# A change to a kernel

A Trainium2 kernel in Tile for eight cores. Each change is traced through the code before it is run; then its result is given, and at the end why.

## The reference

~~~python
import numpy as np
import jax
import jax.numpy as jnp
def _softmax(x, axis=-1):
    return jax.nn.softmax(x, axis=axis)
def _gelu(x):
    return jax.nn.gelu(x, approximate=True)
def _silu(x):
    return jax.nn.silu(x)
def _sigmoid(x):
    return jax.nn.sigmoid(x)
def _layernorm(x, axis=-1, eps=1e-05):
    m = jnp.mean(x, axis=axis, keepdims=True)
    v = jnp.var(x, axis=axis, keepdims=True)
    return (x - m) / jnp.sqrt(v + eps)
def _scatter_add(tgt, idx, src, axis=0):
    return tgt.at[idx].add(src)
def _segment_sum(src, seg, n):
    return jax.ops.segment_sum(src, seg, n)
kernel_name = 'mk_sandwich_d1_jaxref_r8_681cf9'
def setup_float32(seed: int=0):
    np.random.seed(seed)
    _w = jnp.asarray
    def _L0_attn_setup():
        import jax, jax.numpy as jnp
        import numpy as np
        H = 16
        NB = 64
        NH = 6
        key = jax.random.key(0)
        k = jax.random.split(key, 6)
        E = 128
        B, S = (2, 256)
        return {'x': jax.random.normal(k[0], (B, S, E), jnp.float32), 'Wq': jax.random.normal(k[1], (E, E), jnp.float32) * E ** (-0.5), 'bq': jax.random.normal(k[2], (E,), jnp.float32) * 0.02, 'Wv': jax.random.normal(k[3], (E, E), jnp.float32) * E ** (-0.5), 'bv': jax.random.normal(k[4], (E,), jnp.float32) * 0.02, 'hyperplanes': jax.random.normal(k[5], (E // H + 1, NH), jnp.float32)}
    _L0_attn_in = _L0_attn_setup()
    def _L0_ffn_setup():
        import jax, jax.numpy as jnp
        import numpy as np
        D_IN, D_HID = (128, 512)
        def _ternary(key, shape):
            return jax.random.randint(key, shape, -1, 2).astype(jnp.float32)
        def _tlin(x, w, s):
            return jnp.einsum('bsi,oi->bso', x, w) * s
        key = jax.random.key(0)
        ks = jax.random.split(key, 12)
        inv = lambda fan: 1.0 / np.sqrt(fan).astype(np.float32)
        return {'x': jax.random.normal(ks[0], (4, 256, D_IN), dtype=jnp.float32), 'w1_w': _ternary(ks[1], (D_HID, D_IN)), 'w1_s': jax.random.uniform(ks[2], (D_HID,), dtype=jnp.float32) * inv(D_IN), 'w2_w': _ternary(ks[3], (D_HID, D_IN)), 'w2_s': jax.random.uniform(ks[4], (D_HID,), dtype=jnp.float32) * inv(D_IN), 'h1_w': _ternary(ks[5], (D_HID, D_HID)), 'h1_s': jax.random.uniform(ks[6], (D_HID,), dtype=jnp.float32) * inv(D_HID), 'h2_w': _ternary(ks[7], (D_HID, D_HID)), 'h2_s': jax.random.uniform(ks[8], (D_HID,), dtype=jnp.float32) * inv(D_HID), 'w3_w': _ternary(ks[9], (D_IN, D_HID)), 'w3_s': jax.random.uniform(ks[10], (D_IN,), dtype=jnp.float32) * inv(D_HID)}
    _L0_ffn_in = _L0_ffn_setup()
    _d = {'L0_attn_x': _L0_attn_in['x'], 'L0_attn_Wq': _L0_attn_in['Wq'], 'L0_attn_bq': _L0_attn_in['bq'], 'L0_attn_Wv': _L0_attn_in['Wv'], 'L0_attn_bv': _L0_attn_in['bv'], 'L0_attn_hyperplanes': _L0_attn_in['hyperplanes'], 'L0_ffn_w1_w': _L0_ffn_in['w1_w'], 'L0_ffn_w1_s': _L0_ffn_in['w1_s'], 'L0_ffn_w2_w': _L0_ffn_in['w2_w'], 'L0_ffn_w2_s': _L0_ffn_in['w2_s'], 'L0_ffn_h1_w': _L0_ffn_in['h1_w'], 'L0_ffn_h1_s': _L0_ffn_in['h1_s'], 'L0_ffn_h2_w': _L0_ffn_in['h2_w'], 'L0_ffn_h2_s': _L0_ffn_in['h2_s'], 'L0_ffn_w3_w': _L0_ffn_in['w3_w'], 'L0_ffn_w3_s': _L0_ffn_in['w3_s']}
    _x0 = _d['L0_attn_x']
    _d['L0_attn_x'] = jax.random.normal(jax.random.fold_in(jax.random.key(0), 1), (16, 512, 128), dtype=_x0.dtype)
    del _x0
    return _d
def reference_float32(L0_attn_x, L0_attn_Wq, L0_attn_bq, L0_attn_Wv, L0_attn_bv, L0_attn_hyperplanes, L0_ffn_w1_w, L0_ffn_w1_s, L0_ffn_w2_w, L0_ffn_w2_s, L0_ffn_h1_w, L0_ffn_h1_s, L0_ffn_h2_w, L0_ffn_h2_s, L0_ffn_w3_w, L0_ffn_w3_s):
    def _L0_attn_ref(x, Wq, bq, Wv, bv, hyperplanes):
        import jax, jax.numpy as jnp
        import numpy as np
        H = 16
        NB = 64
        NH = 6
        B, S, E = x.shape
        Dh = E // H
        q = (x @ Wq.T + bq).reshape(B, S, H, Dh)
        v = (x @ Wv.T + bv).reshape(B, S, H, Dh)
        qa = jnp.concatenate([q, jnp.ones((B, S, H, 1), q.dtype)], axis=-1)
        proj = jnp.einsum('bshe,en->bshn', qa, hyperplanes)
        bits = (proj >= 0).astype(jnp.int32)
        buckets = jnp.einsum('bshn,n->bsh', bits, 2 ** jnp.arange(NH, dtype=jnp.int32))
        b_hs = buckets.transpose(0, 2, 1)
        q = q.transpose(0, 2, 1, 3)
        v = v.transpose(0, 2, 1, 3)
        scores = jnp.einsum('bhsd,bhtd->bhst', q, q) / jnp.sqrt(jnp.float32(E))
        same = (b_hs[:, :, :, None] == b_hs[:, :, None, :]).astype(scores.dtype)
        coeff = NB - 2 + same
        attn = jax.nn.softmax(scores * coeff, axis=-1)
        out = jnp.einsum('bhst,bhtd->bhsd', attn, v)
        return out.transpose(0, 2, 1, 3).reshape(B, S, E)
    def _L0_ffn_ref(x, w1_w, w1_s, w2_w, w2_s, h1_w, h1_s, h2_w, h2_s, w3_w, w3_s):
        import jax, jax.numpy as jnp
        import numpy as np
        D_IN, D_HID = (128, 512)
        def _ternary(key, shape):
            return jax.random.randint(key, shape, -1, 2).astype(jnp.float32)
        def _tlin(x, w, s):
            return jnp.einsum('bsi,oi->bso', x, w) * s
        h = jax.nn.silu(_tlin(x, w1_w, w1_s)) * _tlin(x, w2_w, w2_s)
        h = jax.nn.gelu(_tlin(h, h1_w, h1_s), approximate=False)
        h = jax.nn.gelu(_tlin(h, h2_w, h2_s), approximate=False)
        return _tlin(h, w3_w, w3_s)
    x = L0_attn_x
    x = x + _layernorm(_L0_attn_ref(_layernorm(x, axis=-1), L0_attn_Wq, L0_attn_bq, L0_attn_Wv, L0_attn_bv, L0_attn_hyperplanes), axis=-1)
    x = x + _layernorm(_L0_ffn_ref(_layernorm(x, axis=-1), L0_ffn_w1_w, L0_ffn_w1_s, L0_ffn_w2_w, L0_ffn_w2_s, L0_ffn_h1_w, L0_ffn_h1_s, L0_ffn_h2_w, L0_ffn_h2_s, L0_ffn_w3_w, L0_ffn_w3_s), axis=-1)
    return x
_drawn_inputs = setup_float32
def setup_float32(seed=0):
    import zlib
    import numpy as np
    out = dict(_drawn_inputs(seed))
    spreads = {}
    factors = {'L0_attn_bv': 3.199}
    for name, (base, spread) in spreads.items():
        noise = np.random.default_rng([zlib.crc32(name.encode()), seed]).standard_normal(out[name].shape)
        drawn = base * np.exp(spread * noise) if base else spread * noise
        out[name] = jnp.asarray(drawn.astype(out[name].dtype))
    for name, factor in factors.items():
        out[name] = (out[name] * factor).astype(out[name].dtype)
    return out
def setup_inputs():
    return {k: jnp.asarray(v).astype(jnp.bfloat16) for k, v in setup_float32(0).items()}
def reference(**inputs):
    out = reference_float32(**{k: v.astype(jnp.float32) for k, v in inputs.items()})
    return jax.tree.map(lambda v: v.astype(jnp.bfloat16), out)
~~~

## The kernel

This version passes the check below.

~~~python
import math
from concourse import mybir
import concourse.bass as bass
ALU = mybir.AluOpType
AF = mybir.ActivationFunctionType
AX = mybir.AxisListType
BF = mybir.dt.bfloat16
F32 = mybir.dt.float32
NB_ = 2
NT = 4
NH = 16
EPS = 1e-5
REC_LO, REC_HI = 1e-31, 1e31
BETA = math.sqrt(62.0 / math.sqrt(128.0))
def input_shard_spec():
    return {"L0_attn_x": (("core_a", "core_b", "hbm"), None, None)}
def kernel(tc, ins, outs):
    nc = tc.nc
    x_in = ins["L0_attn_x"]
    out = outs[0]
    from contextlib import ExitStack
    with ExitStack() as st:
        cp = st.enter_context(tc.sbuf_pool(name="const", bufs=1))
        wp = st.enter_context(tc.sbuf_pool(name="work", bufs=2))
        pp = st.enter_context(tc.psum_pool(name="ps", bufs=1))
        dp = st.enter_context(tc.tile_pool(name="dram", bufs=1, space=bass.MemoryType.DRAM))
        def psS(dt=F32):
            return pp.tile([128, 512 if dt == F32 else 1024], dt, name="s", bufs=7)
        def psM(dt=F32):
            return pp.tile([128, 512 if dt == F32 else 1024], dt, name="m", bufs=1)
        nc.scalar.preload_act_table_set("natural_log_exp_and_others")
        x_sb = cp.tile([128, NB_, NT, 128], BF, name="x_sb")
        wqv = cp.tile([128, 2, 128], BF, name="wqv")
        nc.sync.dma_start(out=x_sb[:, 0], in_=x_in[0, :, :].rearrange("(p i) e -> p i e", i=NT))
        nc.scalar.dma_start(out=wqv[:, 0], in_=ins["L0_attn_Wq"][:, :])
        nc.sync.dma_start(out=wqv[:, 1], in_=ins["L0_attn_Wv"][:, :])
        hyp = cp.tile([9, 6], BF, name="hyp")
        bqc = cp.tile([128, 1], BF, name="bqc")
        bvB = cp.tile([128, 128], BF, name="bvB")
        nc.scalar.dma_start(out=hyp[:], in_=ins["L0_attn_hyperplanes"][:, :])
        nc.sync.dma_start(out=bqc[:], in_=ins["L0_attn_bq"][:].unsqueeze(1))
        nc.sync.dma_start(out=x_sb[:, 1], in_=x_in[1, :, :].rearrange("(p i) e -> p i e", i=NT))
        nc.sync.dma_start(out=bvB[:], in_=ins["L0_attn_bv"][:].partition_broadcast(128))
        ident = cp.tile([128, 128], BF, name="ident")
        nc.gpsimd.memset(ident[:], 0.0)
        nc.gpsimd.affine_select(out=ident[:], in_=ident[:], compare_op=ALU.not_equal, fill=1.0, base=0,
                                pattern=[[-1, 128]], channel_multiplier=1)
        id4 = ident[:].rearrange("p (r k) -> p r k", r=4)
        idg = ident[:].rearrange("p (d g r) -> p g r d", g=4, r=4)
        ones = cp.tile([128, 128], BF, name="ones")
        nc.vector.memset(ones[:], 1.0)
        x_w = cp.tile([128, 512], BF, name="x_w")
        nc.vector.memset(x_w[:], 0.0)
        cst = cp.tile([128, 8], F32, name="cst")
        for col, val in ((0, EPS), (1, math.log(BETA)), (2, 0.0), (3, -0.5)):
            nc.vector.memset(cst[:, col:col + 1], val)
        cmat = cp.tile([128, 128], BF, name="cmat")
        nc.vector.tensor_scalar(cmat[:], ident[:], -1.0 / 128.0, None, ALU.add)
        SelL = cp.tile([128, 2, 4, 4, 32], BF, name="SelL")
        SelR = cp.tile([128, 2, 4, 4, 32], BF, name="SelR")
        selm = cp.tile([16, 4, 4, 32], BF, name="selm")
        w6 = cp.tile([128, 6], BF, name="w6")
        Vp = cp.tile([128, NB_ * NT, NH, 32], BF, name="Vp")
        bm = cp.tile([128, 16], BF, name="bm")
        HB = cp.tile([128, 16, 6], BF, name="HB")
        pw = cp.tile([96, 16], BF, name="pw")
        thr = cp.tile([96, 1], F32, name="thr")
        bq = cp.tile([128, 1], F32, name="bq")
        lones = cp.tile([128, 1], F32, name="lones")
        mk8 = cp.tile([8, 4], BF, name="mk8")
        hmask = cp.tile([128, 1], F32, name="hmask")
        selbv = cp.tile([128, 4, 4, 9], BF, name="selbv")
        wh = cp.tile([128, 256], BF, name="wh")
        wl = cp.tile([128, 128], BF, name="wl")
        rep8 = cp.tile([8, 8, 16], BF, name="rep8")
        perm = cp.tile([128, 8, 16], BF, name="perm")
        hrep = cp.tile([9, 16, 6], BF, name="hrep")
        O = cp.tile([128, NB_ * NT, 128], F32, name="O")
        x1 = cp.tile([128, NB_ * NT, 128], F32, name="x1")
        rec_all = cp.tile([128, NB_ * NT, 16], F32, name="rec_all")
        flag = cp.tile([1, 1], mybir.dt.int32, name="flag")
        def consts_0():
            nc.vector.tensor_scalar(cmat[:], ident[:], -1.0 / 128.0, None, ALU.add)
            with nc.allow_low_precision(reason="one nonzero term"):
                nc.vector.tensor_reduce(out=bm[:], in_=ident[:].rearrange("p (d h) -> p h d", d=8), axis=AX.X, op=ALU.add)
            nc.vector.tensor_reduce(out=lones[:], in_=id4[:, :, 24:25], axis=AX.XY, op=ALU.add)
            nc.vector.tensor_reduce(out=hmask[:], in_=id4[:, :, 0:8], axis=AX.XY, op=ALU.add)
            nc.vector.tensor_scalar(hmask[:], hmask[:], 1.0 / 62.0, None, ALU.mult)
            nc.vector.tensor_tensor(mk8[:], ident[0:8, 0:4], ident[0:8, 4:8], ALU.add)
            nc.vector.tensor_copy(perm[:], ident[:].rearrange("p (h d) -> p d h", d=8))
            nc.vector.tensor_copy(rep8[:], ident[0:8, 0:8].unsqueeze(2).to_broadcast([8, 8, 16]))
            for n in range(6):
                nc.vector.memset(w6[:, n:n + 1], float(2 ** n))
            nc.gpsimd.memset(SelL[:], 0.0)
            pwt = cp.tile([96, 16, 6], BF, name="pwt")
            nc.gpsimd.tensor_tensor(pwt[:], ident[0:96, 0:96].rearrange("p (h n) -> p h n", n=6),
                                    w6[0:96].unsqueeze(1).to_broadcast([96, 16, 6]), ALU.mult)
            for c in (0, 1):
                nc.gpsimd.tensor_copy(SelL[:, 0, :, :, 8 * c:8 * c + 8], idg)
            nc.gpsimd.tensor_copy(SelL[:, 1, :, :, 16:24], idg)
            nc.gpsimd.memset(SelR[:], 0.0)
            for c in (0, 2):
                nc.gpsimd.tensor_copy(SelR[:, 0, :, :, 8 * c:8 * c + 8], idg)
            nc.gpsimd.tensor_copy(SelR[:, 1, :, :, 8:16], idg)
            nc.gpsimd.memset(selm[:], 0.0)
            nc.gpsimd.tensor_copy(selm[:, :, :, 24], ident[0:16, 0:16].rearrange("p (g r) -> p g r", g=4))
            nc.gpsimd.memset(one_row[:], 1.0)
            init_ones(0)
            init_ones(1)
            nc.gpsimd.memset(Vp[:, 0:NT], 0.0)
            nc.gpsimd.memset(Vp[:, 0:NT, :, 8:9], 1.0)
            return pwt
        def warm(n):
            ps = psM()
            for _ in range(n):
                nc.tensor.matmul(ps[:], lhsT=ones[:], rhs=x_w[:], start=True, stop=True)
        def consts_w():
            tp = psS(BF)
            for j in range(2):
                nc.tensor.transpose(tp[:, 128 * j:128 * j + 128], wqv[:, j], ident[:])
            wT = wp.tile([128, 256], BF, name="wT", bufs=1)
            nc.scalar.copy(wT[:, 0:128].rearrange("p (d h) -> p d h", d=8), tp[:, 0:128].rearrange("p (h d) -> p d h", d=8))
            nc.vector.tensor_copy(wT[:, 128:256], tp[:, 128:256])
            yield
            ps = psS()
            nc.tensor.matmul(ps[:, 0:256], lhsT=cmat[:], rhs=wT[:], start=True, stop=True)
            nc.scalar.copy(wh[:], ps[:, 0:256])
            yield
            nc.vector.tensor_tensor(wl[:], ps[:, 0:128], wh[:, 0:128], ALU.subtract)
        def consts_a():
            nc.vector.tensor_copy(hrep[:], hyp[:].unsqueeze(1).to_broadcast([9, 16, 6]))
            ps = psS()
            nc.tensor.matmul(ps[:, 0:6], lhsT=rep8[:].rearrange("p d h -> p (d h)"), rhs=hyp[0:8, :],
                             start=True, stop=True, skip_group_check=True)
            nc.tensor.matmul(ps[0:96, 6:7], lhsT=hrep[:].rearrange("p h n -> p (h n)"), rhs=ident[0:9, 8:9],
                             start=True, stop=True, skip_group_check=True)
            nc.vector.tensor_tensor(HB[:], bm[:].unsqueeze(2).to_broadcast([128, 16, 6]),
                                    ps[:, 0:6].unsqueeze(1).to_broadcast([128, 16, 6]), ALU.mult)
            nc.tensor.matmul(ps[:, 8:9], lhsT=perm[:].rearrange("p d h -> p (d h)"), rhs=bqc[:], start=True, stop=True, skip_group_check=True)
            nc.vector.tensor_scalar(bq[:], ps[:, 8:9], BETA, None, ALU.mult)
            nc.vector.tensor_scalar(thr[:], ps[0:96, 6:7], -BETA, None, ALU.mult)
        def consts_b():
            sb4 = selbv[:, :, :, 0:8]
            nc.gpsimd.tensor_tensor(sb4, bvB[:].rearrange("p (g r d) -> p g r d", g=4, r=4),
                                    id4[:, :, 8:9].unsqueeze(1).to_broadcast([128, 4, 4, 8]), ALU.mult)
            nc.gpsimd.tensor_tensor(sb4, sb4, id4[:, :, 0:8].unsqueeze(1).to_broadcast([128, 4, 4, 8]), ALU.add)
            nc.gpsimd.tensor_copy(selbv[:, :, :, 8], id4[:, :, 8].unsqueeze(1).to_broadcast([128, 4, 4]))
            nc.gpsimd.memset(Vp[:, NT:], 0.0)
            nc.gpsimd.memset(Vp[:, NT:, :, 8:9], 1.0)
        def layernorm_stats(src, nt, name, bias_col, use_pool=False):
            mv = wp.tile([128, nt, 2], F32, name=name + "mv")
            stt = wp.tile([128, nt, 6], F32, name=name + "st")
            for i in range(nt):
                nc.vector.bn_stats(stt[:, i], src(i))
            for i in range(nt):
                nc.vector.bn_aggr(mv[:, i], stt[:, i])
            rs = wp.tile([128, nt], F32, name=name + "rs")
            if use_pool:
                ve = wp.tile([128, nt], F32, name=name + "ve")
                nc.gpsimd.tensor_scalar(ve[:], mv[:, :, 1], EPS, None, ALU.add)
                nc.gpsimd.tensor_tensor(rs[:], ve[:], cst[:, 3:4].to_broadcast([128, nt]), ALU.pow)
            else:
                ln = wp.tile([128, nt], F32, name=name + "ln")
                nc.scalar.activation(ln[:], mv[:, :, 1], AF.Ln, bias=cst[:, 0:1])
                nc.scalar.activation(rs[:], ln[:], AF.Exp, bias=cst[:, bias_col:bias_col + 1], scale=-0.5)
            return mv, rs
        st_b = [dict(L=[None] * 4, R=[None] * 4, H=[None] * 4) for _ in range(NB_)]
        bk_dram = [dp.tile([16, 512], BF, name="bkd%d" % b) for b in range(NB_)]
        Lt = [cp.tile([128, 4, 512], BF, name="Lt%d" % b) for b in range(NB_)]
        Rt = [cp.tile([128, 4, 512], BF, name="Rt%d" % b) for b in range(NB_)]
        Ht = [cp.tile([128, 4, 512], BF, name="Ht%d" % b) for b in range(NB_)]
        one_row = cp.tile([16, 512], BF, name="one_row")
        dL = [dp.tile([32, 16, 512], BF, name="dL%d" % b) for b in range(NB_)]
        dR = [dp.tile([32, 16, 512], BF, name="dR%d" % b) for b in range(NB_)]
        dH = [dp.tile([32, 16, 512], BF, name="dH%d" % b) for b in range(NB_)]
        def evac_L(b, g, ps):
            nc.scalar.activation(Lt[b][:, g], ps[:], AF.Identity, bias=lones[:])
            nc.gpsimd.tensor_scalar(Ht[b][:, g], Lt[b][:, g], hmask[:], None, ALU.mult)
        def st_rows(dst, lo, src):
            nc.sync.dma_start(out=dst[lo:lo + 8].rearrange("d h f -> (d h) f"), in_=src[:])
        def ld_rows(t, n, src, g0):
            for r in range(4):
                nc.sync.dma_start(out=t[32 * r:32 * r + n, g0:4], in_=src[:].rearrange("k (g r) f -> r k g f", r=4)[r, :, g0:4])
        def init_ones(b):
            nc.sync.dma_start(out=dL[b][24], in_=one_row[:])
            for t, lo in ((dL[b], 25), (dR[b], 25), (dH[b], 8)):
                nc.sync.dma_start(out=t[lo:32].rearrange("k h f -> h k f"), in_=x_w[0:16, :].unsqueeze(1).to_broadcast([16, 32 - lo, 512]))
        def mm_R(b, g, ps):
            S = st_b[b]
            nc.tensor.matmul(ps[:], lhsT=SelR[:, 0, g].rearrange("p r k -> p (r k)"), rhs=S["HI"][:], start=True, stop=False)
            nc.tensor.matmul(ps[:], lhsT=SelR[:, 1, g].rearrange("p r k -> p (r k)"), rhs=S["LO"][:], start=False, stop=False)
        def end_R(b, g, ps):
            nc.tensor.matmul(ps[:], lhsT=selm[:, g].rearrange("p r k -> p (r k)"), rhs=st_b[b]["mrow"][:], start=False, stop=True)
            nc.scalar.copy(Rt[b][:, g], ps[:])
        def prep(b):
            S = st_b[b]
            first = b == 0
            tp = psS(BF)
            for i in range(NT):
                nc.tensor.transpose(tp[:, 128 * i:128 * i + 128], x_sb[:, b, i], ident[:])
            xT = wp.tile([128, 512], BF, name="xT")
            nc.scalar.copy(xT[:], tp[:, 0:512])
            mv, rs = layernorm_stats(lambda i: x_sb[:, b, i], NT, "l1", 1)
            yield
            rs8 = wp.tile([128, 8], BF, name="rs8")
            nc.vector.tensor_copy(rs8[:, 0:4], rs[:])
            nc.vector.tensor_tensor(rs8[:, 4:8], rs[:], rs8[:, 0:4], ALU.subtract)
            rt = psS(BF)
            nc.tensor.transpose(rt[0:8, 0:128], rs8[:], ident[:])
            zr = wp.tile([8, NT, 128], BF, name="zr")
            nc.vector.tensor_tensor(zr[:], mk8[:].unsqueeze(2).to_broadcast([8, NT, 128]),
                                    rt[0:8, 0:128].unsqueeze(1).to_broadcast([8, NT, 128]), ALU.mult)
            yield
            pr = psS()
            nc.tensor.matmul(pr[:], lhsT=wh[:, 0:128], rhs=xT[:], start=True, stop=False)
            nc.tensor.matmul(pr[:], lhsT=wl[:], rhs=xT[:], start=False, stop=True)
            rb_ps = psS()
            nc.tensor.matmul(rb_ps[:], lhsT=ones[0:8, :], rhs=zr[:].rearrange("p t e -> p (t e)"), start=True, stop=True)
            prs = wp.tile([128, 512], F32, name="prs", bufs=1)
            nc.scalar.copy(prs[:], pr[:])
            yield
            Pf = wp.tile([128, 512], F32, name="Pf", bufs=1)
            nc.vector.tensor_tensor(Pf[:], prs[:], rb_ps[:], ALU.mult)
            HI = cp.tile([128, 512], BF, name="HI%d" % b)
            LO = cp.tile([128, 512], BF, name="LO%d" % b)
            S["HI"], S["LO"] = HI, LO
            nc.scalar.activation(HI[:], Pf[:], AF.Identity, bias=bq[:])
            yield
            nc.vector.scalar_tensor_tensor(LO[:], Pf[:], bq[:], HI[:], ALU.add, ALU.subtract)
            bp = psS()
            nc.tensor.matmul(bp[0:96, :], lhsT=HB[:].rearrange("p h n -> p (h n)"), rhs=HI[:], start=True, stop=False)
            if first:
                Lps = psS()
                nc.tensor.matmul(Lps[:], lhsT=SelL[:, 0, 0].rearrange("p r k -> p (r k)"), rhs=HI[:], start=True, stop=False)
            nc.tensor.matmul(bp[0:96, :], lhsT=HB[:].rearrange("p h n -> p (h n)"), rhs=LO[:], start=False, stop=True)
            if first:
                nc.tensor.matmul(Lps[:], lhsT=SelL[:, 1, 0].rearrange("p r k -> p (r k)"), rhs=LO[:], start=False, stop=True)
            pm = wp.tile([128, 2], F32, name="pm")
            nc.vector.tensor_reduce(out=pm[:, 0:1], in_=HI[:], axis=AX.X, op=ALU.max)
            g0 = 1 if first else 0
            st_rows(dL[b], 0, HI)
            st_rows(dL[b], 8, HI)
            st_rows(dL[b], 16, LO)
            ld_rows(Lt[b], 32, dL[b], g0)
            hd = wp.tile([128, 512], BF, name="hd", bufs=1)
            nc.gpsimd.tensor_scalar(hd[:], HI[:], 1.0 / 62.0, 1.0, ALU.mult, ALU.mult)
            st_rows(dH[b], 0, hd)
            ld_rows(Ht[b], 32, dH[b], g0)
            if first:
                evac_L(b, 0, Lps)
            sq = wp.tile([128, 512], BF, name="sq", bufs=1)
            nc.gpsimd.tensor_tensor(sq[:], HI[:], HI[:], ALU.mult)
            yield
            bits = wp.tile([96, 512], BF, name="bits")
            nc.vector.tensor_scalar(bits[:], bp[0:96, :], thr[:], None, ALU.is_ge)
            nc.vector.tensor_reduce(out=pm[:, 1:2], in_=HI[:], axis=AX.X, op=ALU.min)
            Bb = cp.tile([128, NH, 512], BF, name="big", bufs=2)
            S["Bb"] = Bb
            def bcast(hs):
                for h in hs:
                    ps = psS()
                    nc.tensor.matmul(ps[:], lhsT=pw[:, h:h + 1].to_broadcast([96, 128]), rhs=bits[:], start=True, stop=True)
                    nc.scalar.copy(Bb[:, h], ps[:])
            if first:
                bcast((0, 1))
            bt_ps = psS()
            for i in range(NT):
                nc.tensor.matmul(bt_ps[:, 16 * i:16 * i + 16], lhsT=bits[:, 128 * i:128 * i + 128], rhs=pw[:], start=(i == 0), stop=(i == 3), skip_group_check=True)
            bt = cp.tile([128, NT, 16], F32, name="bt%d" % b)
            nc.vector.tensor_copy(bt[:], bt_ps[:, 0:64].rearrange("p (t h) -> p t h", h=16))
            S["bt"] = bt
            yield
            c1 = wp.tile([128, 512], BF, name="c1", bufs=1)
            c2 = wp.tile([128, 512], BF, name="c2", bufs=1)
            nc.vector.tensor_scalar(c1[:], HI[:], pm[:, 0:1], None, ALU.mult)
            nc.vector.tensor_scalar(c2[:], HI[:], pm[:, 1:2], None, ALU.mult)
            nc.vector.tensor_tensor(c1[:], c1[:], c2[:], ALU.max)
            bk = psS()
            nc.tensor.matmul(bk[0:16, :], lhsT=pw[:], rhs=bits[:], start=True, stop=True)
            bkr = wp.tile([16, 512], BF, name="bkr")
            nc.scalar.copy(bkr[:], bk[0:16, :])
            nc.sync.dma_start(out=bk_dram[b][:], in_=bkr[:])
            for g in range(1 if first else 0, 4):
                nc.sync.dma_start(out=Bb[:, 4 * g:4 * g + 4], in_=bk_dram[b][4 * g:4 * g + 4, :].partition_broadcast(128))
            if first:
                bcast((2, 3))
            st_rows(dR[b], 0, HI)
            st_rows(dR[b], 8, LO)
            st_rows(dR[b], 16, HI)
            yield
            es = psS()
            ct = psS(BF)
            for i in range(NT):
                nc.tensor.transpose(ct[:, 128 * i:128 * i + 128], c1[:, 128 * i:128 * i + 128], ident[:])
            for i in range(NT):
                nc.tensor.matmul(es[:, 16 * i:16 * i + 16], lhsT=sq[:, 128 * i:128 * i + 128], rhs=bm[:], start=(i == 0), stop=(i == 3), skip_group_check=True)
            em = wp.tile([128, NT * 16], F32, name="em")
            em3 = em[:].rearrange("p (t h) -> p t h", t=4)
            nc.vector.tensor_reduce(out=em3, in_=ct[:, 0:512].rearrange("p (t d h) -> p t h d", t=4, d=8), axis=AX.X, op=ALU.max)
            nc.vector.tensor_tensor(em[:], em[:], es[:, 0:64], ALU.max)
            mn = wp.tile([128, NT, 16], BF, name="mn")
            nc.vector.tensor_scalar(mn[:].rearrange("p t h -> p (t h)"), em[:], -63.0 / 62.0, -5.0, ALU.mult, ALU.add)
            yield
            if first:
                Rps = psS()
                mm_R(b, 0, Rps)
            set_mrow(b, mn)
            if first:
                end_R(b, 0, Rps)
            nc.sync.dma_start(out=dR[b][24], in_=S["mrow"][:])
            ld_rows(Rt[b], 32, dR[b], g0)
            yield
            vps = psS()
            for i in range(NT):
                nc.tensor.matmul(vps[:, 128 * i:128 * i + 128], lhsT=xT[:, 128 * i:128 * i + 128], rhs=wh[:, 128:256], start=(i == 0), stop=(i == 3), skip_group_check=True)
            rsv = wp.tile([128, NT], F32, name="rsv")
            nc.gpsimd.tensor_scalar(rsv[:], rs[:], 1.0 / BETA, 1.0, ALU.mult, ALU.mult)
            for i in range(NT):
                nc.scalar.activation(Vp[:, NT * b + i, :, 0:8], vps[:, 128 * i:128 * i + 128].rearrange("p (h d) -> p h d", d=8), AF.Copy, scale=rsv[:, i:i + 1])
            yield
        def set_mrow(b, mn):
            mp = psS()
            for i in range(NT):
                nc.tensor.matmul(mp[0:16, 128 * i:128 * i + 128], lhsT=mn[:, i], rhs=ident[:], start=(i == 0), stop=(i == 3), skip_group_check=True)
            mrow = wp.tile([16, 512], BF, name="mrow")
            nc.scalar.copy(mrow[:], mp[0:16, :])
            st_b[b]["mrow"] = mrow
        OFF = (0, 512, 896, 1152)
        SYM = {(g, half): False for g in range(4) for half in range(2)}
        scur = {}
        mcur = {}
        Ecur = {}
        units = [(b, g, half, i) for b in range(NB_) for g in range(4) for i in range(NT) for half in range(2)]
        def do_s(u):
            if u >= len(units):
                return
            b, g, half, i = units[u]
            S = st_b[b]
            L = Lt[b][:, g]
            sym = SYM[g, half]
            c0 = 128 * i if sym else 0
            w = 512 - c0
            if sym and i == 0:
                for j in range(2):
                    mcur[b, g, half, j] = wp.tile([128, 1280], BF, name="M", bufs=6)
            sp = []
            for j in range(2):
                r = 2 * half + j
                rr = slice(32 * r, 32 * r + 32)
                ps = psS()
                nc.tensor.matmul(ps[:, 0:w], lhsT=L[rr, 128 * i:128 * i + 128], rhs=Ht[b][rr, g, c0:512], start=True, stop=True)
                sp.append(ps)
            for j in range(2):
                h = 4 * g + 2 * half + j
                dst = mcur[b, g, half, j][:, OFF[i]:OFF[i] + w] if sym else sp[j][:]
                nc.vector.scalar_tensor_tensor(dst, S["Bb"][:, h, c0:512], S["bt"][:, i, h:h + 1], sp[j][:, 0:w], ALU.is_equal, ALU.mult)
            scur[u] = sp
        def do_a(u):
            b, g, half, i = units[u]
            S = st_b[b]
            L, R = Lt[b][:, g], Rt[b][:, g]
            sym = SYM[g, half]
            A = [psS() for _ in range(2)] if sym else scur[u]
            for j in range(2):
                r = 2 * half + j
                rr = slice(32 * r, 32 * r + 32)
                nc.tensor.matmul(A[j][:], lhsT=L[rr, 128 * i:128 * i + 128], rhs=R[rr, :], start=sym, stop=not sym, skip_group_check=True)
            if sym:
                for j in range(2):
                    M = mcur[b, g, half, j]
                    for k in range(i):
                        o = OFF[k] + 128 * (i - k)
                        nc.tensor.matmul(A[j][:, 128 * k:128 * k + 128], lhsT=M[:, o:o + 128], rhs=ident[:], start=False, stop=False, skip_group_check=True)
                    nc.tensor.matmul(A[j][:, 128 * i:512], lhsT=ident[:], rhs=M[:, OFF[i]:OFF[i] + 512 - 128 * i], start=False, stop=True, skip_group_check=True)
            for j in range(2):
                E = wp.tile([128, 512], BF, name="E", bufs=24)
                nc.scalar.activation(E[:], A[j][:], AF.Exp)
                Ecur[b, g, i, 2 * half + j] = E
        otc = {}
        def av_part(b, g, i):
            if i == 0:
                otc[b, g] = psM()
            OT = otc[b, g]
            for r in range(4):
                nc.tensor.matmul(OT[32 * r:32 * r + 32, :], lhsT=Vp[:, NT * b + i, 4 * g + r, :], rhs=Ecur[b, g, i, r][:],
                                 start=(i == 0), stop=(i == NT - 1), skip_group_check=True)
        def av_end(b, g, late=False):
            OTs = wp.tile([128, 512], BF, name="OTs")
            nc.scalar.copy(OTs[:], otc[b, g][:])
            yield
            ot = psM()
            otv = ot[:].rearrange("p (t r k) -> p t r k", t=4, r=4)
            for i in range(NT):
                nc.tensor.matmul(otv[:, i, :, 0:9], lhsT=OTs[:, 128 * i:128 * i + 128], rhs=selbv[:, g], start=(i == 0), stop=(i == 3), skip_group_check=True)
            Og = O[:, NT * b:NT * b + NT, 32 * g:32 * g + 32].rearrange("p t (r d) -> p t r d", d=8)
            rec = rec_all[:, NT * b:NT * b + NT, 4 * g:4 * g + 4]
            if late or (b == 1 and g == 3):
                nc.vector.reciprocal(rec, otv[:, :, :, 8])
                nc.vector.tensor_tensor(Og, otv[:, :, :, 0:8], rec.unsqueeze(3).to_broadcast([128, NT, 4, 8]), ALU.mult)
            else:
                ots = wp.tile([128, NT, 4, 8], F32, name="ots")
                nc.vector.reciprocal(rec, otv[:, :, :, 8])
                nc.scalar.copy(ots[:], otv[:, :, :, 0:8])
                nc.gpsimd.tensor_tensor(Og, ots[:], rec.unsqueeze(3).to_broadcast([128, NT, 4, 8]), ALU.mult)
            yield
        xn2T = cp.tile([128, NB_, 512], BF, name="xn2T")
        def post_attn(b, bg=False):
            eng = nc.gpsimd if bg else nc.vector
            sl = slice(NT * b, NT * b + NT)
            def stats(src, name):
                stt = wp.tile([128, NT, 6], F32, name=name + "st")
                mv = wp.tile([128, NT, 2], F32, name=name + "mv")
                for i in range(NT):
                    nc.vector.bn_stats(stt[:, i], src[:, NT * b + i])
                    if i % 2 == 1:
                        yield
                for i in range(NT):
                    nc.vector.bn_aggr(mv[:, i], stt[:, i])
                yield
                rs = wp.tile([128, NT], F32, name=name + "rs")
                ve = wp.tile([128, NT], F32, name=name + "ve")
                nc.gpsimd.tensor_scalar(ve[:], mv[:, :, 1], EPS, None, ALU.add)
                nc.gpsimd.tensor_tensor(rs[:], ve[:], cst[:, 3:4].to_broadcast([128, NT]), ALU.pow)
                yield
                yield
                res[name] = (mv, rs)
            res = {}
            yield from stats(O, "l2")
            mv, rs = res["l2"]
            t = wp.tile([128, NT, 128], F32, name="lt")
            for i in range(NT):
                eng.tensor_scalar(t[:, i], O[:, NT * b + i], mv[:, i, 0:1], rs[:, i:i + 1], ALU.subtract, ALU.mult)
            eng.tensor_tensor(x1[:, sl], t[:], x_sb[:, b], ALU.add)
            for _ in range(4 if bg else 0):
                yield
            yield from stats(x1, "l3")
            mv, rs = res["l3"]
            xn = wp.tile([128, NT, 128], BF, name="xn2")
            for i in range(NT):
                eng.tensor_scalar(xn[:, i], x1[:, NT * b + i], mv[:, i, 0:1], rs[:, i:i + 1], ALU.subtract, ALU.mult)
            for _ in range(4 if bg else 0):
                yield
            tp = psS(BF)
            for i in range(NT):
                nc.tensor.transpose(tp[:, 128 * i:128 * i + 128], xn[:, i], ident[:])
            if bg:
                nc.scalar.copy(xn2T[:, b], tp[:, 0:512])
            else:
                nc.vector.tensor_copy(xn2T[:, b], tp[:, 0:512])
            yield
        w1T = cp.tile([128, 4, 128], BF, name="w1T")
        w2T = cp.tile([128, 4, 128], BF, name="w2T")
        h1T = cp.tile([128, 4, 512], BF, name="h1T")
        h2T = cp.tile([128, 4, 512], BF, name="h2T")
        w3T = cp.tile([128, 4, 128], BF, name="w3T")
        def prep_weights():
            nc.gpsimd.tensor_copy(sc[:], sc_b[:])
            nc.gpsimd.tensor_scalar(sh[:], sc[:, 0:4], 0.5, 1.0, ALU.mult, ALU.mult)
            nc.gpsimd.tensor_tensor(s12[:], sh[:], sc[:, 4:8], ALU.mult)
            nc.gpsimd.tensor_scalar(w3n[:], w3n[:], sc[:, 16:17], 1.0, ALU.mult, ALU.mult)
            def tr(srcs, dst):
                tp = psS(BF)
                for j, src in enumerate(srcs):
                    nc.tensor.transpose(tp[:, 128 * j:128 * j + 128], src, ident[:])
                nc.scalar.copy(dst, tp[:, 0:512])
            tr([w1n[:, m] for m in range(4)], w1T[:].rearrange("p m o -> p (m o)"))
            yield
            tr([w2n[:, m] for m in range(4)], w2T[:].rearrange("p m o -> p (m o)"))
            yield
            for (src, dst) in ((h1n, h1T), (h2n, h2T)):
                for k in range(4):
                    tr([src[:, m, 128 * k:128 * k + 128] for m in range(4)], dst[:, k])
                    yield
            tr([w3n[:, 128 * k:128 * k + 128] for k in range(4)], w3T[:].rearrange("p k o -> p (k o)"))
            yield
        gT, h1o, h2o = [None] * 2, [None] * 2, [None] * 2
        def ff():
            return cp.tile([128, 4, 512], BF, name="ff", bufs=4)
        yo = cp.tile([128, NB_ * NT, 128], BF, name="yo")
        def ffn_a_m(b, m):
            if gT[b] is None:
                gT[b] = ff()
            ps = [psS(), psS()]
            nc.tensor.matmul(ps[0][:], lhsT=w1T[:, m], rhs=xn2T[:, b], start=True, stop=True)
            nc.tensor.matmul(ps[1][:], lhsT=w2T[:, m], rhs=xn2T[:, b], start=True, stop=True)
            if b == 0:
                s = wp.tile([128, 512], BF, name="silu", bufs=2)
                nc.scalar.activation(s[:], ps[0][:], AF.Silu, scale=sc[:, m:m + 1])
                nc.vector.scalar_tensor_tensor(gT[b][:, m], ps[1][:], sc[:, 4 + m:5 + m], s[:], ALU.mult, ALU.mult)
            else:
                s = wp.tile([128, 512], F32, name="silu_t", bufs=2)
                u = wp.tile([128, 512], F32, name="silu_u", bufs=2)
                nc.scalar.activation(s[:], ps[0][:], AF.Tanh, scale=sh[:, m:m + 1])
                nc.vector.scalar_tensor_tensor(u[:], s[:], 1.0, ps[0][:], ALU.add, ALU.mult)
                nc.vector.scalar_tensor_tensor(gT[b][:, m], ps[1][:], s12[:, m:m + 1], u[:], ALU.mult, ALU.mult)
        def ffn_h(src, wT, dst, sbase, b):
            if dst[b] is None:
                dst[b] = ff()
            for m in range(4):
                ps = psS()
                for k in range(4):
                    nc.tensor.matmul(ps[:], lhsT=wT[:, k, 128 * m:128 * m + 128], rhs=src[b][:, k], start=(k == 0), stop=(k == 3))
                nc.scalar.activation(dst[b][:, m], ps[:], AF.Gelu, scale=sc[:, sbase + m:sbase + m + 1])
                yield
        def ffn_out(b):
            ps = psS()
            for i in range(NT):
                for k in range(4):
                    nc.tensor.matmul(ps[:, 128 * i:128 * i + 128], lhsT=h2o[b][:, k, 128 * i:128 * i + 128], rhs=w3T[:, k],
                                     start=(i == 0 and k == 0), stop=(i == 3 and k == 3), skip_group_check=True)
            mv, rs = layernorm_stats(lambda i: ps[:, 128 * i:128 * i + 128], NT, "l4", 2, use_pool=True)
            t = wp.tile([128, NT, 128], F32, name="lt4")
            for i in range(NT):
                nc.vector.tensor_scalar(t[:, i], ps[:, 128 * i:128 * i + 128], mv[:, i, 0:1], rs[:, i:i + 1], ALU.subtract, ALU.mult)
            nc.vector.tensor_tensor(yo[:, NT * b:NT * b + NT], t[:], x1[:, NT * b:NT * b + NT], ALU.add)
        def drain(gen):
            for _ in gen:
                pass
        sc_b = cp.tile([128, 17], BF, name="sc_b")
        sc = cp.tile([128, 17], F32, name="sc")
        sh = cp.tile([128, 4], F32, name="sh")
        s12 = cp.tile([128, 4], F32, name="s12")
        w1n = cp.tile([128, 4, 128], BF, name="w1n")
        w2n = cp.tile([128, 4, 128], BF, name="w2n")
        h1n = cp.tile([128, 4, 512], BF, name="h1n")
        h2n = cp.tile([128, 4, 512], BF, name="h2n")
        w3n = cp.tile([128, 512], BF, name="w3n")
        def load_weights():
            nc.sync.dma_start(out=w1n[:], in_=ins["L0_ffn_w1_w"][:, :].rearrange("(m p) i -> p m i", p=128))
            nc.sync.dma_start(out=w2n[:], in_=ins["L0_ffn_w2_w"][:, :].rearrange("(m p) i -> p m i", p=128))
            nc.sync.dma_start(out=h1n[:], in_=ins["L0_ffn_h1_w"][:, :].rearrange("(m p) i -> p m i", p=128))
            nc.sync.dma_start(out=h2n[:], in_=ins["L0_ffn_h2_w"][:, :].rearrange("(m p) i -> p m i", p=128))
            nc.sync.dma_start(out=w3n[:], in_=ins["L0_ffn_w3_w"][:, :])
            for k, n in enumerate(("w1_s", "w2_s", "h1_s", "h2_s")):
                nc.sync.dma_start(out=sc_b[:, 4 * k:4 * k + 4], in_=ins["L0_ffn_" + n][:].rearrange("(m p) -> p m", p=128))
            nc.sync.dma_start(out=sc_b[:, 16:17], in_=ins["L0_ffn_w3_s"][:].unsqueeze(1))
        ET = mybir.EngineType
        SW = (ET.PE, ET.DVE, ET.Activation, ET.Pool)
        def check_den():
            ra = rec_all[:].rearrange("p t h -> p (t h)")
            ok = wp.tile([128, 128], F32, name="ok", bufs=1)
            cnt = wp.tile([128, 1], F32, name="cnt", bufs=1)
            cntb = wp.tile([128, 1], BF, name="cntb", bufs=1)
            nc.vector.scalar_tensor_tensor(ok[:], ra, REC_HI, ra, ALU.is_le, ALU.mult)
            nc.vector.tensor_scalar(ok[:], ok[:], REC_LO, None, ALU.is_ge)
            nc.vector.tensor_reduce(out=cnt[:], in_=ok[:], axis=AX.X, op=ALU.add)
            nc.vector.tensor_copy(cntb[:], cnt[:])
            ps = psS()
            nc.tensor.matmul(ps[0:1, 0:1], lhsT=cntb[:], rhs=ones[:, 0:1], start=True, stop=True)
            nc.vector.tensor_scalar(flag[:], ps[0:1, 0:1], 16383.5, None, ALU.is_lt)
        def exact_rerun():
            keep = wp.tile([128, 1], F32, name="keep", bufs=1)
            nc.vector.tensor_scalar(keep[:], lones[:], -1.0, 1.0, ALU.mult, ALU.add)
            for b in range(NB_):
                S = st_b[b]
                mx = wp.tile([128, NT, 16], F32, name="mx", bufs=1)
                mn = wp.tile([128, NT, 16], BF, name="mn")
                for g in range(4):
                    nc.vector.tensor_scalar(Rt[b][:, g], Rt[b][:, g], keep[:], None, ALU.mult)
                    for i in range(NT):
                        for r in range(4):
                            h = 4 * g + r
                            rr = slice(32 * r, 32 * r + 32)
                            lt = Lt[b][rr, g, 128 * i:128 * i + 128]
                            ps = psS()
                            nc.tensor.matmul(ps[:], lhsT=lt, rhs=Ht[b][rr, g, :], start=True, stop=True)
                            nc.vector.scalar_tensor_tensor(ps[:], S["Bb"][:, h], S["bt"][:, i, h:h + 1], ps[:], ALU.is_equal, ALU.mult)
                            nc.tensor.matmul(ps[:], lhsT=lt, rhs=Rt[b][rr, g, :], start=False, stop=True, skip_group_check=True)
                            nc.vector.tensor_reduce(out=mx[:, i, h:h + 1], in_=ps[:], axis=AX.X, op=ALU.max)
                nc.vector.tensor_scalar(mn[:], mx[:], -1.0, None, ALU.mult)
                set_mrow(b, mn)
                for g in range(4):
                    ps = psS()
                    nc.tensor.matmul(ps[:], lhsT=selm[:, g].rearrange("p r k -> p (r k)"), rhs=S["mrow"][:], start=True, stop=True)
                    nc.vector.tensor_tensor(Rt[b][:, g], Rt[b][:, g], ps[:], ALU.add)
                    for i in range(NT):
                        for half in range(2):
                            u = units.index((b, g, half, i))
                            do_s(u)
                            do_a(u)
                        av_part(b, g, i)
                    drain(av_end(b, g, late=True))
                drain(post_attn(b))
            for m in range(4):
                ffn_a_m(0, m)
            for src, wT, dst, sb in ((gT, h1T, h1o, 8), (h1o, h2T, h2o, 12)):
                drain(ffn_h(src, wT, dst, sb, 0))
            for m in range(4):
                ffn_a_m(1, m)
        LA, AVLAG, WARM0, WARM1, WARM2 = 2, 2, 5, 2, 3
        with tc.manual_schedule(engines={ET.PE, ET.DVE, ET.Activation, ET.Pool, ET.SP}):
            pwt = consts_0()
            cw = consts_w()
            p0 = prep(0)
            p1 = prep(1)
            warm(WARM0)
            next(cw)
            next(p0)
            with nc.allow_low_precision(reason="one nonzero term"):
                nc.vector.tensor_reduce(out=pw[:], in_=pwt[:], axis=AX.X, op=ALU.add)
            next(cw)
            drain(cw)
            next(p0)
            consts_a()
            next(p0)
            next(p1)
            next(p0)
            warm(WARM1)
            next(p0)
            next(p1)
            next(p1)
            next(p0)
            next(p1)
            next(p0)
            next(p1)
            consts_b()
            next(p0)
            next(p1)
            do_s(0)
            next(p0)
            load_weights()
            next(p1)
            do_s(1)
            next(p1)
            next(p0)
            next(p1)
            next(p1)
            fifo = []
            def idle(n):
                for _ in range(n):
                    yield
            def gsteps(fn, *args):
                fn(*args)
                yield
            fifo.append(idle(10))
            fifo.append(prep_weights())
            avf, pst = [], []
            def misc():
                while fifo:
                    try:
                        next(fifo[0])
                        return
                    except StopIteration:
                        fifo.pop(0)
            avq = []
            for u in range(len(units)):
                do_a(u)
                do_s(u + LA)
                b, g, half, i = units[u]
                if avq and avq[0][0] <= u:
                    _, ab, ag, ai = avq.pop(0)
                    av_part(ab, ag, ai)
                    if ai == 3:
                        avf.append(av_end(ab, ag))
                        if ag == 3:
                            pst.append(post_attn(ab, bg=ab == 0))
                if avf:
                    if next(avf[0], 1):
                        avf.pop(0)
                elif pst:
                    if next(pst[0], 1):
                        pst.pop(0)
                else:
                    misc()
                if half == 1:
                    avq.append((u + AVLAG, b, g, i))
            while fifo:
                misc()
            for q in avf + pst:
                drain(q)
            def fill(n):
                ps = psS()
                for _ in range(n):
                    nc.tensor.matmul(ps[:], lhsT=ones[:], rhs=x_w[:], start=True, stop=True)
            nc.scalar.preload_act_table_set("silu_and_others")
            for _, ab, ag, ai in avq:
                fill(2)
                av_part(ab, ag, ai)
            ae = av_end(1, 3)
            next(ae)
            ffn_a_m(0, 0)
            next(ae)
            pa = post_attn(1)
            next(pa)
            next(pa)
            for m in range(1, 4):
                ffn_a_m(0, m)
                next(pa, None)
            nc.scalar.preload_act_table_set("gelu_and_others")
            for src, wT, dst, sb in ((gT, h1T, h1o, 8), (h1o, h2T, h2o, 12)):
                for _ in ffn_h(src, wT, dst, sb, 0):
                    next(pa, None)
            drain(pa)
            check_den()
            for m in range(4):
                ffn_a_m(1, m)
            bad = nc.values_load(flag[0:1, 0:1], engines=SW, min_val=0, max_val=1,
                                 skip_runtime_bounds_check_because="the flag is the result of a comparison, 0 or 1")
        for arm in tc.Switch({e: bad for e in SW}, 2):
            if arm:
                exact_rerun()
        ov = out[:, :, :].rearrange("(r b) (p i) e -> p r b i e", b=NB_, i=NT)
        def gather(b):
            every = cp.tile([128, NH, 512], BF, name="big", bufs=2)
            ev = every[:, 0:8]
            with tc.collective(replica_groups=[list(range(8))], shared_outs=[ev], sems=1) as cc:
                (recv,) = cc.sems
                cc.remote_dma_broadcast_einops(ev, yo[:, NT * b:NT * b + NT].rearrange("p t e -> p (t e)"), remote_sem=recv, repeat="R p f -> S p R f")
                cc.wait_inc(recv, 16, acquire=[ev])
            for k in range(4):
                eng = nc.sync if k % 2 == 0 else nc.scalar
                eng.dma_start(out=ov[:, 2 * k:2 * k + 2, b].rearrange("p r i e -> p r (i e)"), in_=every[:, 2 * k:2 * k + 2])
        ffn_out(0)
        gather(0)
        drain(ffn_h(gT, h1T, h1o, 8, 1))
        drain(ffn_h(h1o, h2T, h2o, 12, 1))
        ffn_out(1)
        gather(1)
~~~

## The check

Each version is built for the chip and then run in the instruction-level simulator with its race detector on. The run must end, and the outputs must be finite and agree with the reference within bounds. A version can fail by a data race, a semaphore race, a deadlock, NaN or inf, wrong values, a read of memory that it has not written, or a refusal by the build. The simulator fills memory that was never written with NaN and refuses most reads of bytes that still belong to an earlier tile. Tile gives a tile its slot at its first write; tiles of one tag take their slots in the order in which the code first writes them, while other ready work may be reordered; a deadlock over slots is found when the kernel is built.

## Change 1, to the kernel above

~~~diff
--- before.py
+++ after.py
@@ -299,7 +299,7 @@
             nc.vector.tensor_reduce(out=em3, in_=ct[:, 0:512].rearrange("p (t d h) -> p t h d", t=4, d=8), axis=AX.X, op=ALU.max)
             nc.vector.tensor_tensor(em[:], em[:], es[:, 0:64], ALU.max)
             mn = wp.tile([128, NT, 16], BF, name="mn")
-            nc.vector.tensor_scalar(mn[:].rearrange("p t h -> p (t h)"), em[:], -63.0 / 62.0, -5.0, ALU.mult, ALU.add)
+            nc.vector.tensor_scalar(mn[:].rearrange("p t h -> p (t h)"), em[:], -63.0 / 62.0, -92.0, ALU.mult, ALU.add)
             yield
             if first:
                 Rps = psS()
~~~

### Trace

1. The diff has one hunk. In `prep(b)` the additive constant of the `tensor_scalar` writing `mn` goes from -5.0 to -92.0. `mn` is bf16 [128, 4, 16], pool `work`, written for b = 0 and 1. It flows to `set_mrow`, `mrow`, `dR[b][24]`, row 24 of each 32-row block of `Rt[b]`, and so the exponent in `do_a`. No semaphore, tag, shape or index moves.

2. Is the instruction still legal? `em` is SBUF fp32, `mn` SBUF bf16, and -92.0 is an fp32 immediate like -5.0. No new tensor is read, and memory use is unchanged. Orders and waits are untouched, so races and slot deadlocks gain nothing here.

3. What does the row mean? `evac_L` adds `lones` and `dL[b][24]` holds `one_row`, so row 24 of L is 1. `do_a` adds `mrow[s]` to every key's score against query s. Then `nc.scalar.activation(E[:], A[j][:], AF.Exp)` stores bf16. A uniform shift cancels in softmax only while the exponentials remain representable.

4. How large is the shift against the scores? `es` is the head's sum of HI², that is 62/sqrt(128) times |q|², about 5.48|q|². The diagonal always satisfies `is_equal`, so its score is 63/62 of that. `em = max(ct, es)`, and `mn = -63/62*em - 92`. Where `es` wins, the diagonal exponent is about -92. Where `ct` wins it is lower. Formerly it was about -5, giving exp(-5) = 6.7e-3.

5. Does bf16 rounding of `mn` rescue it? With |q|² near 8, `em` is about 44 and `mn` about -137; the bf16 spacing between 128 and 256 is 1, an error of at most 0.5. Between 256 and 512 it is at most 1. The exponent remains near -92, within about one.

6. Could other keys lift the denominator? A small-norm query can have a key whose score exceeds `em`, perhaps by several units or more. A large-norm query has its own diagonal as the dominant term, and `em` at least its square. There are 2 × 16 × 512 = 16384 denominators on a core, with |q|² spread widely around 8, so many rows keep a sum near exp(-92), about 1.1e-40. That is below the smallest normal fp32, 1.2e-38, and may be zero if the table saturates or a subnormal is dropped.

7. Trace unit (b=0, g=0). `av_part` accumulates E against `Vp`, whose column 8 is 1.0, so column 8 is the denominator. `av_end` copies it to bf16 and moves it through `selbv`. Then `nc.vector.reciprocal(rec, otv[:, :, :, 8])` runs. The reciprocal of 1.1e-40 is 9e39, above the fp32 maximum of 3.4e38; that of 0 is also inf. Any denominator below about 2.9e-39 gives inf. Whether subnormals are kept does not matter.

8. What follows? `nc.gpsimd.tensor_tensor(Og, ots[:], rec...)` multiplies a zero or tiny numerator by inf, giving NaN or inf in `O`. `post_attn(0)` carries it through `bn_stats`, `x1` and `xn2T`, then `ffn_a_m(0, m)` and both `ffn_h` passes. All this precedes the guard.

9. Does `check_den` repair it? For inf, `ra <= REC_HI` is 0, and 0 times inf is NaN; `is_ge` on NaN counts as 0. Finite values above 1e31 also count 0. The count falls below 16383.5, `flag` is 1 and arm 1 runs `exact_rerun`.

10. Is the rerun itself sound? `keep` zeroes row 24 of finite `Rt`, `mx` takes the true maximum, a new `mrow` is added, and `O`, `x1`, `xn2T`, `gT` and the block-0 `h1o`/`h2o` are rewritten. `ffn_out` would then read finite data, so the final output would probably be right. This corrects any reading of step 8 as necessarily poisoning the output. The inf and NaN of steps 7 to 9 have nevertheless already been produced.

11. Ranking: the first fault is inf from `reciprocal` in the first groups, a matter of data and certain on any schedule. NaN in `O` and `ok` follows. The check says outputs must be finite, while its failure list has NaN or inf as such; how it treats non-finite intermediates later overwritten is not printed. The rerun is the only route to a pass. Since the non-finite values arise on the way, the forecast is a failure by NaN or inf.

Verdict before the run: it produces NaN or inf (chance of passing: 22 in 100).

### Result

The version produced NaN or inf.

~~~text
concourse.bass_interp.WorkerFailure: Worker process crashed during simulation: 1 (exit code 1), 2 (exit code 1), 3 (exit code 1), 4 (exit code 1), 5 (exit code 1), 6 (exit code 1), 7 (exit code 1), 8 (exit code 1)
Worker 1 raised bass_rust.NonfiniteError: rec_all_155 has 8872 nonfinite elements, 54.150390625%
(The other workers' errors are in this exception's `raised`, and on stderr.)
~~~

## Trying a fix

Step 7 found it: `reciprocal` of denominators near exp(-92) leaves nonfinite elements in `rec_all`; the message counts 8872, 54.15% of those checked, on worker 1. The offset -92.0 must shrink, since exp underflows before any later scaling could help; -40.0 keeps a deeper shift than -5.0.

~~~diff
--- before.py
+++ after.py
@@ -300,5 +300,5 @@
             nc.vector.tensor_tensor(em[:], em[:], es[:, 0:64], ALU.max)
             mn = wp.tile([128, NT, 16], BF, name="mn")
-            nc.vector.tensor_scalar(mn[:].rearrange("p t h -> p (t h)"), em[:], -63.0 / 62.0, -92.0, ALU.mult, ALU.add)
+            nc.vector.tensor_scalar(mn[:].rearrange("p t h -> p (t h)"), em[:], -63.0 / 62.0, -40.0, ALU.mult, ALU.add)
             yield
             if first:
~~~

Where `es` wins, the diagonal alone gives about exp(-40), 4e-18, whose reciprocal 2e17 is below `REC_HI`. Rows where `ct` wins may lie lower, but have about 31 units before 1e-31 and more before inf. The shift cancels in softmax and overflow room grows. Coarser rounding of `mn` is common to all keys of a query. Counts, tiles and waits are unchanged, so the remaining risk is an unusually low row. Chance of passing: 93 in 100.

The patched version passed the check.

With -40.0 the patched version passed (not run on a chip), so the patch cures the fault. It gives up 52 of the 87 units by which the change lowered the exponent. The pass does not show the smallest denominator or whether `flag` stayed 0. "exp underflows before any later scaling could help" is not shown: 1.1e-40 is a subnormal fp32, and no run shows that it is lost before `reciprocal`.

## Why change 1 failed

The rule comes from the message: a nonfinite intermediate can stop the run. Before the change, -5.0 left the diagonal near exp(-5), or 6.7e-3, where `es` wins. The message names no instruction. The read of `rec` in the `tensor_tensor` of `av_end` is the likely place: it comes right after `reciprocal` and before `check_den`, and its view, broadcast to [128, NT, 4, 8], also has 16384 elements.

By the code, inf fails the `REC_HI` test, 0 times inf is NaN, the count falls, and `exact_rerun` rewrites `rec_all`, `O`, `x1`, `xn2T` and the FFN inputs from finite operands (not run). If `is_ge` of NaN gives 0 on the chip, the rerun would replace these values there, and only the checker would object.

The trace in hindsight. The forecast was right, by the right cause. Step 7 decided it, and steps 3 to 6 supply the shift and its size. The pass of the patched version, which differs in the offset alone, bears them out. Step 11 left open how nonfinite intermediates are treated: the first result settles that they stop the run. It does not settle step 11's placing in the first groups, since no instruction is named. The guard and the rerun of steps 9 and 10 remain untested on nonfinite values. Step 9 rested on `is_ge` of NaN counting as 0, which neither run shows.

To carry over. When a softmax shift constant changes, compute the smallest denominator it allows and test its reciprocal against the fp32 maximum. A later rerun that overwrites the inf does not help where the checker stops at a nonfinite intermediate.
